# A change to a kernel

A Trainium2 kernel in raw Bass. Each change is traced through the code before it is run; then its result is given, and at the end why.

## The inputs

From the reference program:

~~~python
kernel_name = 'mk_metaformer_d1_conv_nhwc256_r2_ea769a'
~~~

The reference program's inputs, by name, type and shape:

~~~text
x: float32 [4, 64, 64, 128]
L0_conv_Wr: float32 [128, 32]
L0_conv_br: float32 [32]
L0_conv_gamma: float32 [32]
L0_conv_beta: float32 [32]
L0_conv_mean: float32 [32]
L0_conv_var: float32 [32]
L0_conv_Ws: float32 [32, 144]
L0_conv_bs: float32 [144]
L0_conv_Wi: float32 [128, 128]
L0_conv_bi: float32 [128]
L0_ffn_W_gat: float32 [128, 16]
L0_ffn_att_src: float32 [4, 4]
L0_ffn_att_dst: float32 [4, 4]
L0_ffn_b_gat: float32 [16]
L0_ffn_ln_gamma: float32 [16]
L0_ffn_ln_beta: float32 [16]
L0_ffn_W1: float32 [4, 128, 256]
L0_ffn_b1: float32 [4, 256]
L0_ffn_W2: float32 [4, 256, 128]
L0_ffn_b2: float32 [4, 128]
L0_ffn_edge_index: int32 [2, 524288]
~~~

## The kernel

This version passes the check below. Parts that the changes do not touch are left out, as marked.

~~~python
from contextlib import ExitStack
import concourse.bass as bass
from concourse import mybir
F32 = mybir.dt.float32
I32 = mybir.dt.int32
ALU = mybir.AluOpType
ACT = mybir.ActivationFunctionType
AX = mybir.AxisListType
P = 128
NB, NY, NX, C = 4, 64, 64, 128
M = NB * NY * NX
PAIRS = NB // 2
TILES = M // P
EDGES = 524288
COLS = EDGES // P
LOG_E, LOG_C = 19, 12
SRC_BITS = 14
SINK = M
KEY_BASE = 2 * M
DROPPED = 4 * M
KK, GROUPS = 9, 16
TAPS = KK * C
CR = 32
HEADS, EXPERTS, HID = 4, 4, 256
HE = HEADS * EXPERTS
ROW = HE + HEADS
NODE = ROW + HEADS
ST = 2 * HEADS + HE
QUARTER = COLS // 4
QUARTERS = (0, 2, 1, 3)
T = 64
MIN_STEPS = 3
MOST_SHARED = 6
BIG = 1.0e30
ROWS = 4
CHUNKS = NY // ROWS
TOK = ROWS * P
LV = 64
SKIP = float(1 << 20)
TR, FA = True, False
def some(n):
    return not isinstance(n, int) or n > 0
def metaformer_block(nc, x, Wr, br, gamma, beta, mean, var, Ws, bs, Wi, bi,
# ... lines 44 to 46 left out
    with ctx:
        def sb(name, shape, dt=F32, where=ctx):
            return where.enter_context(nc.sbuf_tensor("sb_" + name, shape, dt))
        def dram(name, shape, dt=F32):
            return nc.dram_tensor("scr_" + name, shape, dt, kind="Internal").ap()
        def sem(name):
            return ctx.enter_context(nc.semaphore(name))
        ds = bass.ds
        keys_d = dram("keys", [EDGES + COLS])
# ... lines 56 to 69 left out
        node = sb("node", [P, TILES, NODE])
        part = sb("part", [P, 1], I32)
        partf = sb("partf", [P, 1])
        sign_i = sb("sign_i", [P, LOG_E - LOG_C], I32)
        signs = sb("signs", [P, LOG_E - LOG_C])
        wr = sb("wr", [C, CR])
# ... lines 76 to 84 left out
        endT = sb("endT", [P, 2, P])
        endO = sb("endO", [P, 2, P])
        endG = sb("endG", [P, 4, TILES])
        posi = sb("posi", [P, 2, TILES], I32)
        cnt = sb("cnt", [P, 8])
        cnti = sb("cnti", [P, 4], I32)
        keys_at = sb("keys_at", [P, 1], I32)
        border_f = sb("border_f", [P, 2])
        border_at = sb("border_at", [P, 2], I32)
        keyb = sb("keyb", [P, 1 + 2 * T], I32)
        bank = [ctx.enter_context(nc.psum_tensor(f"bank{i}", [P, 512], F32)) for i in range(8)]
        early = ExitStack()
        xi = sb("xi", [P, (NY + 2) * 3 * C], F32, early)
        xa = sb("xa", [P, 2, ROWS, C], F32, early)
        xb = sb("xb", [P, 2, ROWS, C], F32, early)
        xn = sb("xn", [P, 2, ROWS, C], F32, early)
        xnT = sb("xnT", [C, 2, ROWS, P + 4], F32, early)
        rT = sb("rT", [CR + 1, 2, TOK], F32, early)
        wv = sb("wv", [P, 2, ROWS, KK * GROUPS], F32, early)
        prod2 = sb("prod", [P, 2 * TAPS], F32, early)
        prod = prod2[:, :]
        inv = sb("inv", [P, ROWS, C], F32, early)
        tn = sb("tn", [P, ROWS, C], F32, early)
# ... lines 108 to 111 left out
        rstd = sb("rstd", [P, 2, ROWS], F32, early)
        found = sb("found", [P, P * LV], F32, early)
        samples = sb("samples", [P, P], F32, early)
        target = sb("target", [P, 2, P], I32, early)
        rank1 = sb("rank1", [P, 2, P], F32, early)
        rank2 = sb("rank2", [P, 2, P], F32, early)
        row1 = sb("row1", [P, 2, P], I32, early)
        row2 = sb("row2", [P, 2, P], I32, early)
        lvl2 = sb("lvl2", [P, LV], F32, early)
        zero = sb("zero", [1, 1], F32, early)
        key_bufs = [xi[:, 0:COLS], xi[:, COLS:2 * COLS]]
        tmp_a, tmp_b = xi[:, 2 * COLS:3 * COLS], xi[:, 3 * COLS:4 * COLS]
        pos, quo, fit = (prod[:, 2 * TILES * k:2 * TILES * (k + 1)].rearrange("p (a t) -> p a t", a=2)
                         for k in range(3))
        quoi = prod[:, 6 * TILES:8 * TILES].bitcast(I32).rearrange("p (a t) -> p a t", a=2)
        nonempty = prod[:, 8 * TILES:9 * TILES].unsqueeze(1)
        early.close()
        srcs = sb("srcs", [P, 2, T], I32)
        step_i = sb("step_i", [P, 2, T], I32)
        no_offset = sb("no_offset", [P, T], I32)
        clsi = sb("clsi", [P, T + 1], I32)
        same = sb("same", [P, 2, T])
        reset = sb("reset", [P, 2, T])
        rows_g = sb("rows_g", [P, 2, T, ROW])
        dch = sb("dch", [P, 2, T, HEADS])
        df = sb("df", [P, T + 1, HEADS])
        score = sb("score", [P, T, HEADS])
        ex = sb("ex", [P, T, 2, HEADS])
        pv = sb("pv", [P, T, HE])
        state = sb("state", [P, 2, T + 1, ST])
        edge_i = sb("edge_i", [P, 10], I32)
        edge_f = sb("edge_f", [P, 12])
        adst0 = sb("adst0", [P, HEADS])
        chk = sb("chk", [1, 2, P], I32)
        chf = sb("chf", [1, 5, P])
        cprev = sb("cprev", [P, ST])
        fixs = sb("fixs", [P, ST])
        fixo = sb("fixo", [P, ST])
        fixe = sb("fixe", [P, 2, HEADS])
        endf = sb("endf", [P, 1])
        last_row = sb("last_row", [P, ROW])
        gat_p = sb("gat_p", [P, 3, HE])
        agg = sb("agg", [P, TILES, ST])
        one4 = sb("one4", [P, 4, TILES])
        gate = sb("gate", [P, TILES, EXPERTS])
        w1 = sb("w1", [C, EXPERTS, HID])
        w2 = sb("w2", [P, EXPERTS, 2, C])
        b1c = sb("b1c", [P, EXPERTS, 2])
        b2r = sb("b2r", [1, EXPERTS * C])
# ... lines 161 to 173 left out
        def sems(names):
            return [sem(n) for n in names.split()]
        (ident_zero, consts_made, dst_loaded, src_loaded, params_loaded, small_ready,
         bn_root, bn_ready, found_zero, zeros_stored) = sems(
            "ident_zero consts_made dst_loaded src_loaded params_loaded small_ready "
            "bn_root bn_ready found_zero zeros_stored")
        (phase_sorted, flipped, act_placed, keys_final, keys_stored, levels_stored,
         samples_loaded, ranked) = sems(
            "phase_sorted flipped act_placed keys_final keys_stored levels_stored "
            "samples_loaded ranked")
# ... lines 184 to 212 left out
        def pair_rows(t, q, i2, c):
            return t[2 * q + i2, ds(c * ROWS, ROWS), :, :].rearrange("r x f -> x r f")
        def by_tile(t, i):
            return t.rearrange("(q a y x) -> q y a x", q=PAIRS, a=2, x=NX)[i]
# ... lines 217 to 219 left out
        step_rows = keys_d.bitcast(I32).rearrange("(r k) -> r k", k=2 * T)
        out_v, x_v = out, x
        def over(row, n, where=1):
            v = row.unsqueeze(where)
            shape = list(v.shape)
            shape[where] = n
            return v.to_broadcast(shape)
        def sort_plan():
            steps, before = LOG_C * (LOG_C - 1) // 2 + 1 + LOG_C, []
            for k in range(LOG_C + 1, LOG_E + 1):
                before.append(steps % 2)
                steps += 1 + k - LOG_C
                before.append(steps % 2)
                steps += 1 + LOG_C
            return before, steps % 2
        key_before, key_at_end = sort_plan()
        sorted_keys = key_bufs[key_at_end]
        def params():
            col = [(bn[:, k:k + 1], v.unsqueeze(1)) for k, v in enumerate((br, gamma, beta, mean, var))]
            return col + [
                (wr[:, :], Wr), (ws[0:CR, :], Ws), (ws[CR:CR + 1, :], bs.unsqueeze(0)), (wi[:, :], Wi),
                (wgat[:, 0:HE], W_gat),
                (att[:, 0], att_src.rearrange("h e -> (h e)").partition_broadcast(P)),
                (att[:, 1], att_dst.rearrange("h e -> (h e)").partition_broadcast(P)),
            ] + [(bi3[j:j + 1, j * C:(j + 1) * C], bi.unsqueeze(0)) for j in range(3)]
        def late_params():
            return ([(gat_p[:, k], v.partition_broadcast(P)) for k, v in enumerate((b_gat, ln_gamma, ln_beta))]
                    + [(w1[:, e], W1[e]) for e in range(EXPERTS)]
                    + [(w2[:, e], W2[e].rearrange("(a p) f -> p a f", a=2)) for e in range(EXPERTS)]
                    + [(b2r[:, :], b2.rearrange("e f -> (e f)").unsqueeze(0))]
                    + [(b1c[:, e], b1[e].rearrange("(a p) -> p a", a=2)) for e in range(EXPERTS)])
        def more(i, n):
            return not isinstance(i, int) or i + n < PAIRS * CHUNKS
        def after(q, c, n):
            if isinstance(c, int) and c + n >= CHUNKS:
                return q + 1, c + n - CHUNKS
            return q, c + n
        def over_chunks(engine, step, first, end):
            half = CHUNKS // 2
            q, a, b = first // half, first % half, (end - 1) % half + 1
            lo, hi = max(a, 1 if q == 0 else 0), min(b, half - 2)
            if a < lo:
                for u in (0, 1):
                    step(q, a, u)
            if lo < hi:
                with engine.Fori(lo, hi) as c2:
                    for u in (0, 1):
                        step(q, c2, u)
            for c in range(2 * max(a, hi), 2 * b):
                step(q, c // 2, c % 2)
        halfway, ends_turn, all_chunks = CHUNKS // 2, CHUNKS // 2 + 2, CHUNKS
        def halves(ap, g):
            return ap.rearrange("p (h d l) -> p h d l", d=2, l=1 << g)
        block = ctx.enter_context(nc.Block())
        @block.sync
        def _(sp):
            def put(to, of, s):
                sp.dma_start(to, of).then_inc(s, 16)
# ... lines 278 to 283 left out
            def load_xa(q, c, u):
                for i2 in (0, 1):
                    put(xa[i2::2, u], pair_rows(x_v, q, i2, c), xa_in[u])
            def load_xb(q, c, u):
                for i2 in (0, 1):
                    put(xb[i2::2, u], pair_rows(x_v, q, i2, c), xb_in[u])
# ... lines 290 to 319 left out
            def store_nodes(q):
                sp.wait_ge(node_ready, CHUNKS * (q + 1))
                for i2 in (0, 1):
                    b = (2 * q + i2) * NY * NX
                    part_of = node[i2::2, q * NY:(q + 1) * NY]
                    put(node_d[b:b + NY * NX].rearrange("(y x) f -> x y f", x=NX),
                        part_of[:, :, 0:ROW], node_stored)
                    put(adst_d[b:b + NY * NX].rearrange("(y x) f -> x y f", x=NX),
                        part_of[:, :, ROW:NODE], node_stored)
            def turn_ends(k):
                sp.wait_ge(ranked, 4 * k + 5)
                put(ends_d[k, 1:M + 1].rearrange("(p c) -> p c", p=P), ends[:, k], ends_stored)
                if k == 0:
# ... lines 333 to 350 left out
            steps = sp.value_load(cnti[0:1, 0:1], min_val=MIN_STEPS, max_val=COLS // (2 * T))
            sp.wait_ge(border_found, 48)
            put(borders_d, edge_i[:, 0:2], border_stored)
            sp.wait_ge(border_stored, 16)
# ... lines 355 to 365 left out
            def edge_step(k):
                for u in (0, 1):
                    if some(k):
                        sp.wait_ge(dch_used[u], k)
                    put(dch[:, u], starts_runs[:, ds((2 * k + u) * T, T)], dch_in[u])
                for u in (0, 1):
                    sp.wait_ge(state_ready, 2 * k + u + 1)
                    put(state_runs[:, ds((2 * k + u) * T, T)], state[:, u, 1:], state_out[u])
# ... lines 374 to 390 left out
            def store_step(q, c4, b):
                g, turn = CHUNKS * q + 4 * c4 + b, CHUNKS // 4 * q + c4
                sp.wait_ge(mixed, g + 1)
                for i2 in (0, 1):
                    put(pair_rows(out_v, q, i2, 4 * c4 + b),
                        x2_in[i2::2, b].rearrange("p (r f) -> p r f", f=C), out_stored[b])
                if more(g, 4):
                    put(hid_y[:, b], y_d[ds(g + 4, 1)].squeeze(0), tokens_in[b])
                    sp.wait_ge(out_stored[b], 32 * (turn + 1))
                    put(x2_in[:, b], x2_d[ds(g + 4, 1)].squeeze(0), tokens_in[b])
# ... lines 401 to 409 left out
        def _(pool):
            pool.memset(ident[:, :], 0.0).then_inc(ident_zero, 1)
            pool.memset(valid[:, :, :], 1.0).then_inc(ident_zero, 1)
            pool.memset(bi3[:, :], 0.0).then_inc(ident_zero, 1)
            pool.iota(part[:, :], pattern=[[0, 1]], base=0, channel_multiplier=1).then_inc(consts_made, 1)
            for k in (0, 1):
                pool.iota(target[:, k], pattern=[[1, P]], base=1 + KEY_BASE + k * SINK,
                          channel_multiplier=P).then_inc(consts_made, 1)
            pool.wait_ge(ident_zero, 3)
            pool.affine_select(out=ident[:, :], in_=ident[:, :], compare_op=ALU.not_equal, fill=1.0,
                               base=0, pattern=[[-1, P]], channel_multiplier=1).then_inc(consts_made, 1)
            pool.affine_select(out=valid[:, :, :], in_=valid[:, :, :], compare_op=ALU.not_equal,
                               fill=0.0, base=0, pattern=[[1, NX], [0, 2]],
                               channel_multiplier=NX).then_inc(ident_zero, 1)
            pool.wait_ge(ident_zero, 4)
            pool.affine_select(out=valid[:, :, :], in_=valid[:, :, :], compare_op=ALU.not_equal,
                               fill=0.0, base=-(3 * NX - 1), pattern=[[1, NX], [0, 2]],
                               channel_multiplier=NX).then_inc(consts_made, 1)
            pool.memset(found[:, :], 0.0).then_inc(found_zero, 1)
            pool.wait_ge(found_zero, 1)
            for flat in (starts_d, state_d):
                flat = flat.rearrange("(p c) h -> p (c h)", p=P)
                for k in range(0, flat.shape[1], P * LV):
                    pool.dma_start(flat[:, k:k + P * LV], found[:, :]).then_inc(zeros_stored, 16)
            zeros = COLS * (HEADS + ST) // (P * LV)
            def gather(to, table, index, s, bound=None):
                kw = {} if bound is None else dict(bounds_check=bound, oob_is_err=False)
                pool.indirect_dma_start(to, None, table, bass.IndirectOffsetOnAxis(ap=index, axis=0),
                                        **kw).then_inc(s, 16)
            def scatter(table, index, of, s, bound):
                pool.indirect_dma_start(table, bass.IndirectOffsetOnAxis(ap=index, axis=0), of, None,
                                        bounds_check=bound, oob_is_err=False).then_inc(s, 16)
            pool.wait_ge(levels_stored, 32)
            pool.wait_ge(keys_stored, 32)
            for n in range(8):
                level, k, h = n // 2 % 2, n // 4, n % 2
                pool.wait_ge(ranked, max(1, n))
                table, index = (level2_d, row1) if level == 0 else (key_rows, row2)
                for c in range(h * P // 2, (h + 1) * P // 2):
                    gather(found[:, c * LV:(c + 1) * LV], table, index[:, k, c:c + 1], rows_found[h])
            pool.wait_ge(counted, 1)
            gather(keyb[:, 1:], step_rows, keys_at[:, :], keys_in)
            pool.wait_ge(grid_ready, 1)
            pool.wait_ge(zeros_stored, 16 * zeros)
            for t in range(TILES):
                if t % ROWS == 0:
                    pool.wait_ge(node_ready, t // ROWS + 1)
                scatter(starts_d, posi[:, 1, t:t + 1], node[:, t, ROW:NODE], starts_scattered, EDGES - 1)
            pool.wait_ge(prev_zero, 1)
            one_key = keys_d.bitcast(I32).unsqueeze(1)
            pool.memset(no_offset[:, :], 0).then_inc(consts_made, 1)
            pool.wait_ge(consts_made, 6)
            pool.wait_ge(keys_in, 16)
            gather(edge_i[:, 0:1], step_rows, keys_at[:, :], border_found)
            gather(edge_i[:, 1:2], one_key, border_at[:, 0:1], border_found)
            gather(edge_i[:, 2:3], one_key, border_at[:, 1:2], border_found, EDGES - 1)
            pool.wait_ge(border_ready, 1)
            pool.wait_ge(node_stored, 16 * 8)
            gather(adst0[:, :], adst_d, edge_i[:, 6:7], adst0_loaded)
            gather(endf[:, :], ends_d[0].unsqueeze(1), edge_i[:, 8:9], end_found)
            steps = pool.value_load(cnti[0:1, 0:1], min_val=MIN_STEPS, max_val=COLS // (2 * T))
            with pool.Fori(0, steps) as k:
                for u in (0, 1):
                    pool.wait_ge(sources_ready, 2 * k + u + 1)
                    pool.tensor_tensor(step_i[:, u], srcs[:, u], no_offset[:, :], ALU.add)
                    pool.drain()
                    if u == 1:
                        gather(keyb[:, 1:], step_rows, keys_at[:, :], keys_in)
                    for j in range(T):
                        gather(rows_g[:, u, j], node_d, step_i[:, u, j:j + 1], rows_in[u])
            pool.wait_ge(end_found, 16)
            pool.wait_ge(fix_placed, 1)
            pool.wait_ge(cprev_loaded, 16)
            gather(fixs[:, :], state_d, edge_i[:, 7:8], fix_got, EDGES - 1)
            pool.wait_ge(fix_ready, 1)
            scatter(state_d, edge_i[:, 7:8], fixo[:, :], fix_stored, EDGES - 1)
            pool.wait_ge(fix_stored, 16)
            pool.wait_ge(agg_cleared, 1)
            for t in range(TILES):
                gather(agg[:, t], state_d, posi[:, 0, t:t + 1], agg_got[t // (TILES // 2)], EDGES - 1)
        @block.tensor
        def _(pe):
            pe.wait_ge(consts_made, 5)
            for n in range(2 * (LOG_E - LOG_C)):
                src = key_bufs[key_before[n]]
# ... lines 495 to 503 left out
            def turn_conv(i, u):
                pe.wait_ge(normed1, i + 1)
                if some(i):
                    pe.wait_ge(xnT_ready, i)
                for r in range(ROWS):
                    last = pe.transpose(bank[0][:, r * P:(r + 1) * P], xn[:, u, r], ident[:, :])
                last.then_inc(turned1, 1)
# ... lines 511 to 532 left out
            def turn_tokens(i):
                pe.wait_ge(normed2, i + 1)
                if some(i):
                    pe.wait_ge(tnT_ready, i)
                for r in range(ROWS):
                    last = pe.transpose(bank[6][:, r * P:(r + 1) * P], tn[:, r], ident[:, :])
                last.then_inc(turned2, 1)
            def node_products(i, u):
                pe.wait_ge(tnT_ready, i + 1)
                if some(i):
                    pe.wait_ge(node_ready, i)
                for r in range(ROWS):
                    last = pe.matmul(bank[7][:, r * NODE:(r + 1) * NODE], tnT[:, u, r * P:(r + 1) * P],
                                     wgat[:, :], start=TR, stop=TR)
                last.then_inc(node_psum, 1)
            def chunk_products(q, c2, u):
                i = CHUNKS * q + 2 * c2 + u
                if some(i):
                    turn_tokens(i - 1)
                if more(i, 2):
                    turn_conv(i + 2, u)
                if some(i):
                    node_products(i - 1, 1 - u)
                if more(i, 2):
                    conv_products(i + 2, u)
# ... lines 558 to 560 left out
            def turn_ends(k):
                pe.wait_ge(ends_ordered, k + 1)
                pe.wait_ge(node_ready, PAIRS * CHUNKS if k else 2 * ends_turn - 1)
                for a in (0, 1):
                    last = pe.transpose(bank[7][:, (2 + a) * P:(3 + a) * P], endO[:, a], ident[:, :])
                last.then_inc(ends_turned, 1)
                pe.wait_ge(ends_taken, k + 1)
# ... lines 568 to 627 left out
            def first_root(i):
                act.wait_ge(stats1, i + 1)
                act.activation(sd[:, 0], mv[:, 0, :, 1], ACT.Sqrt, bias=eps[:, 0:1]).then_inc(root1, 1)
            def take_conv(i, u):
                act.wait_ge(turned1, i + 1)
                if some(i - 1):
                    act.wait_ge(w_psum, i - 1)
                act.activation(xnT[:, u, :, 2:P + 2], bank[0][:, :].rearrange("p (r t) -> p r t", t=P),
                               ACT.Copy).then_inc(xnT_ready, 1)
# ... lines 637 to 649 left out
            def weight_copies(i, u):
                act.wait_ge(w_psum, i + 1)
                if some(i - 1):
                    act.wait_ge(conv_done, i - 1)
                for b in (0, 1):
                    last = act.activation(wv[:, u, 2 * b:2 * b + 2].rearrange("p r k -> p (r k)"),
                                          bank[2 + b][:, 0:2 * KK * GROUPS], ACT.Copy)
                last.then_inc(w_ready, 1)
            def second_root(i):
                act.wait_ge(conv_done, i + 1)
                act.activation(sd[:, 1], mv[:, 1, :, 1], ACT.Sqrt, bias=eps[:, 1:2]).then_inc(root2, 1)
            def take_tokens(i, u, turn):
                act.wait_ge(turned2, i + 1)
                if some(i - 1):
                    act.wait_ge(node_psum, i - 1)
                if some(turn):
                    act.wait_ge(tnT_out[u], 16 * turn)
                act.activation(tnT[:, u], bank[6][:, :], ACT.Copy).then_inc(tnT_ready, 1)
            def node_copies(i):
                act.wait_ge(node_psum, i + 1)
                act.activation(node[:, ds(ROWS * i, ROWS)].rearrange("p r f -> p (r f)"),
                               bank[7][:, 0:ROWS * NODE], ACT.Copy).then_inc(node_ready, 1)
# ... lines 672 to 692 left out
            def take_ends(k):
                act.wait_ge(ends_turned, k + 1)
                act.activation(endG[:, 2 * k:2 * k + 2].rearrange("p a t -> p (a t)"),
                               bank[7][:, 2 * P:4 * P], ACT.Copy).then_inc(ends_taken, 1)
# ... lines 697 to 723 left out
            def edge_exponentials(k, u):
                act.wait_ge(scored, 2 * k + u + 1)
                act.activation(ex[:, :, :, :], ex[:, :, :, :], ACT.Exp).then_inc(weighed, 1)
# ... lines 727 to 759 left out
        def _(dve):
            flush = dve.drain
            dve.wait_ge(consts_made, 5)
            for k in range(LOG_E - LOG_C):
                dve.tensor_scalar(sign_i[:, k:k + 1], part[:, :], k, 1,
                                  ALU.logical_shift_right, ALU.bitwise_and)
            dve.tensor_copy(partf[:, :], part[:, :])
            for k, v in enumerate((1e-6, 1e-5, 1e-3)):
                dve.memset(eps[:, k:k + 1], v)
            dve.memset(zero[:, :], 0.0)
            dve.memset(keyb[:, 0:1], 0)
            for k in (0, 1):
                dve.tensor_scalar(target[:, k], target[:, k], SRC_BITS, None, ALU.logical_shift_left)
            flush()
            dve.tensor_scalar(signs[:, :], sign_i[:, :], -2.0, 1.0, ALU.mult, ALU.add).then_inc(small_ready, 1)
            dve.wait_ge(dst_loaded, 16)
            dve.wait_ge(src_loaded, 16)
            dst, src = key_bufs[0].bitcast(I32), key_bufs[1].bitcast(I32)
            cls, gone = tmp_a.bitcast(I32), tmp_b.bitcast(I32)
            dve.tensor_scalar(src, src, 0, M - 1, ALU.max, ALU.min)
            dve.tensor_scalar(gone, dst, M, DROPPED, ALU.is_ge, ALU.mult)
            flush()
            dve.tensor_scalar(dst, dst, M, None, ALU.min)
            dve.tensor_scalar(cls, src, M - 1, SINK, ALU.is_ge, ALU.mult)
            flush()
            dve.scalar_tensor_tensor(out=dst, in0=dst, scalar=KEY_BASE, in1=cls, op0=ALU.add, op1=ALU.add)
            flush()
            dve.tensor_tensor(dst, dst, gone, ALU.max)
            flush()
            dve.tensor_scalar(dst, dst, SRC_BITS, None, ALU.logical_shift_left)
            flush()
            dve.tensor_tensor(dst, dst, src, ALU.bitwise_or)
# ... lines 792 to 811 left out
            def merge(bits, dir_bit):
                for j in bits[:-1]:
                    compare(j, dir_bit)
                    bufs.reverse()
                    flush()
                for quarter in QUARTERS:
                    compare(bits[-1], dir_bit, quarter).then_inc(phase_sorted, 1)
                bufs.reverse()
# ... lines 820 to 862 left out
            assert bufs[0] is sorted_keys
            dve.tensor_copy(lvl2[:, :], sorted_keys[:, LV - 1:COLS:LV]).then_inc(keys_final, 1)
            dve.wait_ge(params_loaded, 16 * len(params()))
            for k in (0, 1):
                dve.tensor_tensor(prod[:, k * HE:(k + 1) * HE], att[:, k], wgat[:, 0:HE], ALU.mult)
            dve.wait_ge(bn_root, 1)
            dve.reciprocal(bn[:, 5:6], bn[:, 5:6])
            flush()
            for k in (0, 1):
                dve.tensor_reduce(wgat[:, HE + k * HEADS:HE + (k + 1) * HEADS],
                                  prod[:, k * HE:(k + 1) * HE].rearrange("p (h e) -> p h e", e=EXPERTS), AX.X, ALU.add)
            dve.tensor_tensor(bn[:, 5:6], bn[:, 5:6], bn[:, 1:2], ALU.mult)
            dve.tensor_tensor(bn[:, 6:7], bn[:, 0:1], bn[:, 3:4], ALU.subtract)
            flush()
            dve.tensor_tensor(bn[:, 6:7], bn[:, 6:7], bn[:, 5:6], ALU.mult)
            flush()
            dve.tensor_tensor(bn[:, 6:7], bn[:, 6:7], bn[:, 2:3], ALU.add).then_inc(bn_ready, 1)
            dve.wait_ge(samples_loaded, 16)
            dve.wait_ge(zeros_stored, 16 * (COLS * (HEADS + ST) // (P * LV)))
            half = P * LV // P
            for k in (0, 1):
                tg = target[:, k].bitcast(F32)
                for s in range(P // half):
                    v = found[:, :].rearrange("p (c s) -> p c s", s=P)
                    dve.tensor_tensor(v, over(samples[:, :], half), over(tg[:, s * half:(s + 1) * half], P, 2),
                                      ALU.is_lt)
                    flush()
                    dve.tensor_reduce(rank1[:, k, s * half:(s + 1) * half], v, AX.X, ALU.add)
                    flush()
            dve.tensor_scalar(rank1[:, :], rank1[:, :], float(P - 1), None, ALU.min)
            flush()
            dve.tensor_copy(row1[:, :], rank1[:, :]).then_inc(ranked, 1)
            def rank(n):
                level, k, h = n // 2 % 2, n // 4, n % 2
                cols = slice(h * P // 2, (h + 1) * P // 2)
                tg = target[:, k, cols].bitcast(F32)
                v = found[:, h * P // 2 * LV:(h + 1) * P // 2 * LV].rearrange("p (c s) -> p c s", s=LV)
                dve.wait_ge(rows_found[h], 16 * P // 2 * (n // 2 + 1))
                dve.tensor_tensor(v, v, over(tg, LV, 2), ALU.is_lt)
                flush()
                dve.tensor_reduce(rank2[:, k, cols], v, AX.X, ALU.add)
                flush()
                if level == 0:
                    dve.tensor_scalar(rank2[:, k, cols], rank2[:, k, cols], float(LV - 1), None, ALU.min)
                    flush()
                    dve.scalar_tensor_tensor(out=rank1[:, k, cols], in0=rank1[:, k, cols], scalar=float(LV),
                                             in1=rank2[:, k, cols], op0=ALU.mult, op1=ALU.add)
                    flush()
                    dve.tensor_copy(row2[:, k, cols], rank1[:, k, cols]).then_inc(ranked, 1)
                else:
                    dve.scalar_tensor_tensor(out=ends[:, k, cols], in0=rank1[:, k, cols], scalar=float(LV),
                                             in1=rank2[:, k, cols], op0=ALU.mult, op1=ALU.add).then_inc(ranked, 1)
            dve.wait_ge(keys_stored, 32)
            dve.wait_ge(levels_stored, 32)
# ... lines 917 to 922 left out
            def statistics(k, rows, done):
                for r in range(ROWS):
                    dve.bn_stats(stats[:, k, r], rows(r))
                flush()
                for r in range(ROWS):
                    last = dve.bn_aggr(mv[:, k, r], stats[:, k, r])
                last.then_inc(done, 1)
            def first_stats(i, u, turn):
                dve.wait_ge(xa_in[u], 32 * (turn + 1))
                statistics(0, lambda r: xa[:, u, r], stats1)
            def first_norm(i, u):
                dve.wait_ge(root1, i + 1)
                dve.reciprocal(rstd[:, 0], sd[:, 0])
                flush()
                if some(i - 1):
                    dve.wait_ge(turned1, i - 1)
                for r in range(ROWS):
                    last = dve.tensor_scalar(xn[:, u, r], xa[:, u, r], mv[:, 0, r, 0:1],
                                             rstd[:, 0, r:r + 1], ALU.subtract, ALU.mult)
                last.then_inc(normed1, 1)
            def involve(c, u, r):
                patch = xi[:, ds((ROWS * c + r) * 3 * C, TAPS)]
                dve.tensor_tensor(prod[:, r % 2 * TAPS:(r % 2 + 1) * TAPS].rearrange("p (g f k) -> p g f k", g=GROUPS, k=KK),
                                  patch.rearrange("p (g f k) -> p g f k", g=GROUPS, k=KK),
                                  over(wv[:, u, r].rearrange("p (g k) -> p g k", k=KK), C // GROUPS, 2),
                                  ALU.mult)
                flush()
                dve.tensor_reduce(inv[:, r], prod[:, r % 2 * TAPS:(r % 2 + 1) * TAPS].rearrange("p (o k) -> p o k", k=KK),
                                  AX.X, ALU.add)
            def second_norm(i, u):
                dve.wait_ge(root2, i + 1)
                dve.reciprocal(rstd[:, 1], sd[:, 1])
                flush()
                if some(i):
                    dve.wait_ge(turned2, i)
                for r in range(ROWS):
                    last = dve.tensor_scalar(tn[:, r], xb[:, u, r], mv[:, 1, r, 0:1],
                                             rstd[:, 1, r:r + 1], ALU.subtract, ALU.mult)
                last.then_inc(normed2, 1)
# ... lines 962 to 978 left out
                statistics(1, lambda r: xb[:, u, r], conv_done)
            def c_(k):
                return cnt[:, k:k + 1]
            def order_ends(k):
                dve.wait_ge(ends_loaded, 16 * (5 + 4 * k))
                for a in (0, 1):
                    last = dve.tensor_copy(endO[:, a].rearrange("p (x a) -> p a x", a=2),
                                           endT[:, a].rearrange("p (a x) -> p a x", a=2))
                last.then_inc(ends_ordered, 1)
            def find_positions():
                dve.wait_ge(ends_taken, 1)
                per_step = float(2 * T * P)
                dve.tensor_scalar(cnti[:, 0:1], c_(0), 1.0 / per_step, None, ALU.mult)
                flush()
                dve.tensor_copy(c_(2), cnti[:, 0:1])
                flush()
                dve.scalar_tensor_tensor(out=c_(3), in0=c_(2), scalar=per_step, in1=c_(0), op0=ALU.mult, op1=ALU.is_lt)
                flush()
                dve.tensor_tensor(c_(2), c_(2), c_(3), ALU.add)
                flush()
                dve.tensor_scalar(c_(4), c_(2), 1.0, per_step, ALU.subtract, ALU.mult)
                flush()
                dve.tensor_tensor(c_(3), c_(4), c_(0), ALU.is_ge)
                flush()
                dve.tensor_tensor(c_(2), c_(2), c_(3), ALU.subtract)
                flush()
                dve.tensor_scalar(c_(2), c_(2), float(MIN_STEPS), None, ALU.max)
                flush()
                dve.tensor_scalar(c_(4), c_(2), float(2 * T), None, ALU.mult)
                flush()
                dve.tensor_scalar(c_(5), c_(4), -1.0, float(COLS), ALU.mult, ALU.add)
                dve.reciprocal(c_(6), c_(4))
                dve.tensor_copy(cnti[:, 0:1], c_(2))
                dve.tensor_scalar(cnti[:, 2:3], c_(2), float(MOST_SHARED + 1), -1.0, ALU.min, ALU.add)
                dve.tensor_scalar(cnti[:, 3:4], c_(2), float(MOST_SHARED + 1), -2.0, ALU.min, ALU.add)
                dve.tensor_scalar(keys_at[:, :], partf[:, :], c_(2), None, ALU.mult)
                dve.tensor_scalar(border_f[:, 0:1], partf[:, :], 1.0, c_(4), ALU.add, ALU.mult)
                dve.tensor_scalar(border_f[:, 1:2], partf[:, :], c_(4), None, ALU.mult)
                dve.tensor_scalar(c_(7), partf[:, :], 0.0, SKIP, ALU.is_equal, ALU.mult)
                flush()
                dve.tensor_scalar(border_at[:, 0:1], border_f[:, 0:1], -1.0, None, ALU.add)
                dve.scalar_tensor_tensor(out=border_at[:, 1:2], in0=border_f[:, 1:2], scalar=-1.0, in1=c_(7),
                                         op0=ALU.add, op1=ALU.add).then_inc(counted, 1)
                dve.tensor_tensor(nonempty[:, 0], endG[:, 0], endG[:, 1], ALU.is_gt)
                dve.tensor_scalar(pos[:, 0], endG[:, 0], 1.0, None, ALU.subtract)
                dve.tensor_copy(pos[:, 1], endG[:, 1])
                flush()
                dve.tensor_scalar(quoi[:, :], pos[:, :], c_(6), None, ALU.mult)
                flush()
                dve.tensor_copy(quo[:, :], quoi[:, :])
                flush()
                dve.scalar_tensor_tensor(out=fit[:, :], in0=quo[:, :], scalar=c_(4), in1=pos[:, :], op0=ALU.mult, op1=ALU.is_gt)
                flush()
                dve.tensor_tensor(quo[:, :], quo[:, :], fit[:, :], ALU.subtract)
                flush()
                dve.tensor_scalar(fit[:, :], quo[:, :], 1.0, c_(4), ALU.add, ALU.mult)
                flush()
                dve.tensor_tensor(fit[:, :], fit[:, :], pos[:, :], ALU.is_le)
                flush()
                dve.tensor_tensor(quo[:, :], quo[:, :], fit[:, :], ALU.add)
                flush()
                dve.scalar_tensor_tensor(out=pos[:, :], in0=quo[:, :], scalar=c_(5), in1=pos[:, :], op0=ALU.mult, op1=ALU.add)
                flush()
                dve.scalar_tensor_tensor(out=pos[:, :], in0=pos[:, :], scalar=-SKIP,
                                         in1=over(nonempty[:, 0], 2), op0=ALU.add, op1=ALU.mult)
                flush()
                dve.tensor_scalar(posi[:, :], pos[:, :], SKIP, None, ALU.add).then_inc(grid_ready, 1)
            for u in (0, 1):
                first_stats(u, u, 0)
                first_norm(u, u)
            first_stats(2, 0, 1)
            slots = (0, 2, 4, 6, 8, 9, 11, 12, 14)
            for n in range(8):
                over_chunks(dve, conv_step, slots[n], slots[n + 1])
                rank(n)
                if n == 4:
                    order_ends(0)
                if n == 5:
                    find_positions()
                    flush()
            over_chunks(dve, conv_step, slots[8], all_chunks)
            second_norm(PAIRS * CHUNKS - 1, 1)
            dve.memset(edge_i[:, 2:3], 0).then_inc(prev_zero, 1)
            dve.memset(ones[:, :], 1.0).then_inc(ones_ready, 1)
            def new_sources(k, u):
                if u == 0:
                    dve.wait_ge(keys_in, 16 * (k + 1))
                dve.tensor_scalar(srcs[:, u], keyb[:, 1 + u * T:1 + (u + 1) * T], M - 1, None, ALU.bitwise_and)
                dve.tensor_scalar(clsi[:, :], keyb[:, u * T:1 + (u + 1) * T], SRC_BITS, None, ALU.logical_shift_right)
                if u == 1:
                    dve.tensor_copy(keyb[:, 0:1], keyb[:, 2 * T:])
                    dve.tensor_scalar(keys_at[:, :], keys_at[:, :], 1, None, ALU.add)
                flush()
                dve.tensor_tensor(same[:, u], clsi[:, 1:], clsi[:, :T], ALU.is_equal)
                flush()
                dve.tensor_scalar(reset[:, u], same[:, u], -1.0, BIG, ALU.add, ALU.mult).then_inc(sources_ready, 1)
            order_ends(1)
            dve.wait_ge(border_found, 48)
            dve.wait_ge(border_loaded, 16)
            dve.tensor_scalar(edge_i[:, 3:6], edge_i[:, 0:3], SRC_BITS, None, ALU.logical_shift_right)
            dve.tensor_scalar(chk[:, :], chk[:, :], SRC_BITS, None, ALU.logical_shift_right)
            flush()
            def e_(k):
                return edge_f[:, k:k + 1]
            dve.tensor_scalar(edge_f[:, 0:3], edge_i[:, 3:6], float(-KEY_BASE), None, ALU.add)
            dve.tensor_copy(chf[:, 0:2], chk[:, :])
            flush()
            dve.tensor_scalar(edge_i[:, 8:9], e_(0), 1.0, float(M), ALU.add, ALU.min)
            dve.tensor_scalar(edge_i[:, 6:7], e_(0), float(M - 1), None, ALU.min).then_inc(border_ready, 1)
            for u in (0, 1):
                new_sources(0, u)
            def heads(v):
                return v.rearrange("p t (h e) -> p t h e", e=EXPERTS)
            n_sink, lone = one4[:, 2], one4[:, 3]
            a_src, a_dst, h_all = node[:, :, HE:ROW], node[:, :, ROW:NODE], node[:, :, 0:HE]
            dve.wait_ge(late_loaded, 16 * (1 + len(late_params())))
            dve.tensor_tensor(hx[:, 0], a_src, a_dst, ALU.add)
            dve.tensor_tensor(hx[:, 1], a_dst, over(last_row[:, HE:ROW], TILES), ALU.add)
            dve.wait_ge(ends_taken, 2)
            dve.tensor_tensor(n_sink, endG[:, 2], endG[:, 3], ALU.subtract)
            flush()
            for k in (0, 1):
                dve.scalar_tensor_tensor(out=hx[:, k], in0=hx[:, k], scalar=0.2, in1=hx[:, k],
                                         op0=ALU.mult, op1=ALU.max)
            dve.tensor_scalar(lone, n_sink, 0.0, -BIG, ALU.is_equal, ALU.mult)
            flush()
            dve.tensor_tensor(hx[:, 1], hx[:, 1], over(lone, HEADS, 2), ALU.add)
            flush()
            dve.tensor_tensor(hx[:, 2], hx[:, 0], hx[:, 1], ALU.max)
# ... lines 1108 to 1111 left out
            dve.wait_ge(own_weighed, 1)
            dve.tensor_tensor(hx[:, 1], hx[:, 1], over(n_sink, HEADS, 2), ALU.mult)
            dve.tensor_tensor(heads(wide[:, 0]), heads(h_all), over(hx[:, 0], EXPERTS, 3), ALU.mult)
            dve.wait_ge(node_stored, 16 * 8)
            dve.wait_ge(starts_scattered, 16 * TILES)
            dve.tensor_copy(a_src, hx[:, 2])
            flush()
            dve.tensor_tensor(heads(wide[:, 1]), heads(over(last_row[:, 0:HE], TILES)),
                              over(hx[:, 1], EXPERTS, 3), ALU.mult)
            dve.tensor_tensor(a_dst, hx[:, 0], hx[:, 1], ALU.add)
# ... lines 1122 to 1190 left out
            flush()
            dve.tensor_tensor(che[:, :, 0], che[:, :, 0], over(chf[:, 4], HEADS, 2), ALU.add).then_inc(chain_scored, 1)
            dve.wait_ge(chain_weighed, 1)
            dve.tensor_tensor(chp[:, :, 0:HEADS], tails[:, :, HEADS:2 * HEADS], che[:, :, 1], ALU.mult)
# ... lines 1195 to 1219 left out
            flush()
            dve.tensor_scalar(edge_i[:, 7:8], e_(7), SKIP, None, ALU.add).then_inc(fix_placed, 1)
            dve.memset(agg[:, :, 0:HEADS], -BIG)
            dve.memset(agg[:, :, HEADS:ST], 0.0).then_inc(agg_cleared, 1)
# ... lines 1224 to 1285 left out
                def pick(scores, best, chosen, taken):
                    dve.tensor_reduce(best, scores, AX.X, ALU.max)
                    dve.memset(taken, 1.0)
                    flush()
                    dve.tensor_tensor(chosen, scores, over(best, EXPERTS, 2), ALU.is_equal)
                    flush()
                    for e in range(EXPERTS):
                        dve.tensor_tensor(chosen[:, :, e], chosen[:, :, e], taken, ALU.mult)
                        flush()
                        if e < EXPERTS - 1:
                            dve.tensor_tensor(taken, taken, chosen[:, :, e], ALU.subtract)
                            flush()
# ... lines 1298 to 1315 left out
            def mix(g, b, turn):
                dve.wait_ge(tokens_in[b], 32 * (turn + 1))
                for e in range(EXPERTS):
                    for r in range(ROWS):
                        acc = x2_in[:, b, r * C:(r + 1) * C]
                        last = dve.scalar_tensor_tensor(
                            out=acc, in0=hid_y[:, b, (r * EXPERTS + e) * C:(r * EXPERTS + e + 1) * C],
                            scalar=gate[:, ds(ROWS * g + r, 1), e], in1=acc, op0=ALU.mult, op1=ALU.add)
                    if e < EXPERTS - 1:
                        flush()
                last.then_inc(mixed, 1)
# ... lines 1327 to 1331 left out
_NAMES = ['x', 'L0_conv_Wr', 'L0_conv_br', 'L0_conv_gamma', 'L0_conv_beta', 'L0_conv_mean',
# ... lines 1333 to 1336 left out
def kernel(**inputs):
# ... lines 1338 to 1342 left out
    for name in _NAMES:
        a = np.ascontiguousarray(inputs[name])
        arrays[f"in_{name}"] = a
        args.append(nc.dram_tensor(f"in_{name}", a.shape, mybir.dt.from_np(a.dtype),
                                   kind="ExternalInput").ap())
    out = nc.dram_tensor("out_x", (NB, NY, NX, C), F32, kind="ExternalOutput").ap()
# ... lines 1349 to 1352 left out
~~~

## The check

Each version is built for the chip and then run in the instruction-level simulator with its race detector on. The run must end, and the outputs must be finite and agree with the reference within bounds. A version can fail by a data race, a semaphore race, a deadlock, NaN or inf, wrong values, a read of memory that it has not written, or a refusal by the build. The simulator fills memory that was never written with NaN and refuses most reads of bytes that still belong to an earlier tile.

## Change 1, to the kernel above

~~~diff
--- before.py
+++ after.py
@@ -91,6 +91,16 @@
         keys_at = sb("keys_at", [P, 1], I32)
         border_f = sb("border_f", [P, 2])
         border_at = sb("border_at", [P, 2], I32)
+        srcs = sb("srcs", [P, 2, T], I32)
+        step_i = sb("step_i", [P, 2, T], I32)
+        no_offset = sb("no_offset", [P, T], I32)
+        clsi = sb("clsi", [P, T + 1], I32)
+        same = sb("same", [P, 2, T])
+        reset = sb("reset", [P, 2, T])
+        edge_i = sb("edge_i", [P, 10], I32)
+        edge_f = sb("edge_f", [P, 12])
+        adst0 = sb("adst0", [P, HEADS])
+        endf = sb("endf", [P, 1])
         keyb = sb("keyb", [P, 1 + 2 * T], I32)
         bank = [ctx.enter_context(nc.psum_tensor(f"bank{i}", [P, 512], F32)) for i in range(8)]
         early = ExitStack()
@@ -126,12 +136,6 @@
         quoi = prod[:, 6 * TILES:8 * TILES].bitcast(I32).rearrange("p (a t) -> p a t", a=2)
         nonempty = prod[:, 8 * TILES:9 * TILES].unsqueeze(1)
         early.close()
-        srcs = sb("srcs", [P, 2, T], I32)
-        step_i = sb("step_i", [P, 2, T], I32)
-        no_offset = sb("no_offset", [P, T], I32)
-        clsi = sb("clsi", [P, T + 1], I32)
-        same = sb("same", [P, 2, T])
-        reset = sb("reset", [P, 2, T])
         rows_g = sb("rows_g", [P, 2, T, ROW])
         dch = sb("dch", [P, 2, T, HEADS])
         df = sb("df", [P, T + 1, HEADS])
@@ -139,16 +143,12 @@
         ex = sb("ex", [P, T, 2, HEADS])
         pv = sb("pv", [P, T, HE])
         state = sb("state", [P, 2, T + 1, ST])
-        edge_i = sb("edge_i", [P, 10], I32)
-        edge_f = sb("edge_f", [P, 12])
-        adst0 = sb("adst0", [P, HEADS])
         chk = sb("chk", [1, 2, P], I32)
         chf = sb("chf", [1, 5, P])
         cprev = sb("cprev", [P, ST])
         fixs = sb("fixs", [P, ST])
         fixo = sb("fixo", [P, ST])
         fixe = sb("fixe", [P, 2, HEADS])
-        endf = sb("endf", [P, 1])
         last_row = sb("last_row", [P, ROW])
         gat_p = sb("gat_p", [P, 3, HE])
         agg = sb("agg", [P, TILES, ST])
@@ -449,20 +449,19 @@
                     gather(found[:, c * LV:(c + 1) * LV], table, index[:, k, c:c + 1], rows_found[h])
             pool.wait_ge(counted, 1)
             gather(keyb[:, 1:], step_rows, keys_at[:, :], keys_in)
+            pool.memset(no_offset[:, :], 0).then_inc(consts_made, 1)
+            pool.wait_ge(prev_zero, 1)
+            one_key = keys_d.bitcast(I32).unsqueeze(1)
+            gather(edge_i[:, 0:1], step_rows, keys_at[:, :], border_found)
+            gather(edge_i[:, 1:2], one_key, border_at[:, 0:1], border_found)
+            gather(edge_i[:, 2:3], one_key, border_at[:, 1:2], border_found, EDGES - 1)
             pool.wait_ge(grid_ready, 1)
             pool.wait_ge(zeros_stored, 16 * zeros)
             for t in range(TILES):
                 if t % ROWS == 0:
                     pool.wait_ge(node_ready, t // ROWS + 1)
                 scatter(starts_d, posi[:, 1, t:t + 1], node[:, t, ROW:NODE], starts_scattered, EDGES - 1)
-            pool.wait_ge(prev_zero, 1)
-            one_key = keys_d.bitcast(I32).unsqueeze(1)
-            pool.memset(no_offset[:, :], 0).then_inc(consts_made, 1)
             pool.wait_ge(consts_made, 6)
-            pool.wait_ge(keys_in, 16)
-            gather(edge_i[:, 0:1], step_rows, keys_at[:, :], border_found)
-            gather(edge_i[:, 1:2], one_key, border_at[:, 0:1], border_found)
-            gather(edge_i[:, 2:3], one_key, border_at[:, 1:2], border_found, EDGES - 1)
             pool.wait_ge(border_ready, 1)
             pool.wait_ge(node_stored, 16 * 8)
             gather(adst0[:, :], adst_d, edge_i[:, 6:7], adst0_loaded)
@@ -768,6 +767,7 @@
                 dve.memset(eps[:, k:k + 1], v)
             dve.memset(zero[:, :], 0.0)
             dve.memset(keyb[:, 0:1], 0)
+            dve.memset(edge_i[:, 2:3], 0).then_inc(prev_zero, 1)
             for k in (0, 1):
                 dve.tensor_scalar(target[:, k], target[:, k], SRC_BITS, None, ALU.logical_shift_left)
             flush()
@@ -879,19 +879,19 @@
             dve.tensor_tensor(bn[:, 6:7], bn[:, 6:7], bn[:, 2:3], ALU.add).then_inc(bn_ready, 1)
             dve.wait_ge(samples_loaded, 16)
             dve.wait_ge(zeros_stored, 16 * (COLS * (HEADS + ST) // (P * LV)))
-            half = P * LV // P
-            for k in (0, 1):
+            def first_level(k, first, end, space):
                 tg = target[:, k].bitcast(F32)
-                for s in range(P // half):
-                    v = found[:, :].rearrange("p (c s) -> p c s", s=P)
-                    dve.tensor_tensor(v, over(samples[:, :], half), over(tg[:, s * half:(s + 1) * half], P, 2),
-                                      ALU.is_lt)
-                    flush()
-                    dve.tensor_reduce(rank1[:, k, s * half:(s + 1) * half], v, AX.X, ALU.add)
-                    flush()
-            dve.tensor_scalar(rank1[:, :], rank1[:, :], float(P - 1), None, ALU.min)
-            flush()
-            dve.tensor_copy(row1[:, :], rank1[:, :]).then_inc(ranked, 1)
+                n = space.shape[1] // P
+                v = space.rearrange("p (c s) -> p c s", s=P)
+                for c in range(first, end, n):
+                    dve.tensor_tensor(v, over(samples[:, :], n), over(tg[:, c:c + n], P, 2), ALU.is_lt)
+                    flush()
+                    dve.tensor_reduce(rank1[:, k, c:c + n], v, AX.X, ALU.add)
+                    flush()
+                dve.tensor_scalar(rank1[:, k, first:end], rank1[:, k, first:end], float(P - 1), None, ALU.min)
+                flush()
+                return dve.tensor_copy(row1[:, k, first:end], rank1[:, k, first:end])
+            first_level(0, 0, P, found[:, :]).then_inc(ranked, 1)
             def rank(n):
                 level, k, h = n // 2 % 2, n // 4, n % 2
                 cols = slice(h * P // 2, (h + 1) * P // 2)
@@ -985,6 +985,28 @@
                     last = dve.tensor_copy(endO[:, a].rearrange("p (x a) -> p a x", a=2),
                                            endT[:, a].rearrange("p (a x) -> p a x", a=2))
                 last.then_inc(ends_ordered, 1)
+            def new_sources(k, u):
+                if u == 0:
+                    dve.wait_ge(keys_in, 16 * (k + 1))
+                dve.tensor_scalar(srcs[:, u], keyb[:, 1 + u * T:1 + (u + 1) * T], M - 1, None, ALU.bitwise_and)
+                dve.tensor_scalar(clsi[:, :], keyb[:, u * T:1 + (u + 1) * T], SRC_BITS, None, ALU.logical_shift_right)
+                if u == 1:
+                    dve.tensor_copy(keyb[:, 0:1], keyb[:, 2 * T:])
+                    dve.tensor_scalar(keys_at[:, :], keys_at[:, :], 1, None, ALU.add)
+                flush()
+                dve.tensor_tensor(same[:, u], clsi[:, 1:], clsi[:, :T], ALU.is_equal)
+                flush()
+                dve.tensor_scalar(reset[:, u], same[:, u], -1.0, BIG, ALU.add, ALU.mult).then_inc(sources_ready, 1)
+            def e_(k):
+                return edge_f[:, k:k + 1]
+            def borders():
+                dve.wait_ge(border_found, 48)
+                dve.tensor_scalar(edge_i[:, 3:6], edge_i[:, 0:3], SRC_BITS, None, ALU.logical_shift_right)
+                flush()
+                dve.tensor_scalar(edge_f[:, 0:3], edge_i[:, 3:6], float(-KEY_BASE), None, ALU.add)
+                flush()
+                dve.tensor_scalar(edge_i[:, 8:9], e_(0), 1.0, float(M), ALU.add, ALU.min)
+                dve.tensor_scalar(edge_i[:, 6:7], e_(0), float(M - 1), None, ALU.min).then_inc(border_ready, 1)
             def find_positions():
                 dve.wait_ge(ends_taken, 1)
                 per_step = float(2 * T * P)
@@ -1051,42 +1073,27 @@
             for n in range(8):
                 over_chunks(dve, conv_step, slots[n], slots[n + 1])
                 rank(n)
+                if n < 3:
+                    flush()
+                    first_level(1, 48 * n, min(48 * (n + 1), P), prod[:, 0:16 * P])
+                    flush()
                 if n == 4:
                     order_ends(0)
                 if n == 5:
                     find_positions()
                     flush()
+            borders()
+            for u in (0, 1):
+                new_sources(0, u)
+            flush()
             over_chunks(dve, conv_step, slots[8], all_chunks)
             second_norm(PAIRS * CHUNKS - 1, 1)
-            dve.memset(edge_i[:, 2:3], 0).then_inc(prev_zero, 1)
             dve.memset(ones[:, :], 1.0).then_inc(ones_ready, 1)
-            def new_sources(k, u):
-                if u == 0:
-                    dve.wait_ge(keys_in, 16 * (k + 1))
-                dve.tensor_scalar(srcs[:, u], keyb[:, 1 + u * T:1 + (u + 1) * T], M - 1, None, ALU.bitwise_and)
-                dve.tensor_scalar(clsi[:, :], keyb[:, u * T:1 + (u + 1) * T], SRC_BITS, None, ALU.logical_shift_right)
-                if u == 1:
-                    dve.tensor_copy(keyb[:, 0:1], keyb[:, 2 * T:])
-                    dve.tensor_scalar(keys_at[:, :], keys_at[:, :], 1, None, ALU.add)
-                flush()
-                dve.tensor_tensor(same[:, u], clsi[:, 1:], clsi[:, :T], ALU.is_equal)
-                flush()
-                dve.tensor_scalar(reset[:, u], same[:, u], -1.0, BIG, ALU.add, ALU.mult).then_inc(sources_ready, 1)
             order_ends(1)
-            dve.wait_ge(border_found, 48)
             dve.wait_ge(border_loaded, 16)
-            dve.tensor_scalar(edge_i[:, 3:6], edge_i[:, 0:3], SRC_BITS, None, ALU.logical_shift_right)
             dve.tensor_scalar(chk[:, :], chk[:, :], SRC_BITS, None, ALU.logical_shift_right)
             flush()
-            def e_(k):
-                return edge_f[:, k:k + 1]
-            dve.tensor_scalar(edge_f[:, 0:3], edge_i[:, 3:6], float(-KEY_BASE), None, ALU.add)
             dve.tensor_copy(chf[:, 0:2], chk[:, :])
-            flush()
-            dve.tensor_scalar(edge_i[:, 8:9], e_(0), 1.0, float(M), ALU.add, ALU.min)
-            dve.tensor_scalar(edge_i[:, 6:7], e_(0), float(M - 1), None, ALU.min).then_inc(border_ready, 1)
-            for u in (0, 1):
-                new_sources(0, u)
             def heads(v):
                 return v.rearrange("p t (h e) -> p t h e", e=EXPERTS)
             n_sink, lone = one4[:, 2], one4[:, 3]
~~~

### Trace

1. Hunks in order.
 - Ten tensors (`srcs`, `step_i`, `no_offset`, `clsi`, `same`, `reset`, `edge_i`, `edge_f`, `adst0`, `endf`) move from behind `early.close()` to the persistent part.
 - Pool: the `no_offset` memset (`consts_made`), the `prev_zero` wait and three `edge_i` gathers (`border_found`) move ahead of `grid_ready`. `pool.wait_ge(keys_in, 16)` goes.
 - DVE: the `edge_i[:, 2:3]` memset (`prev_zero`) moves to the start.
 - DVE: ranking becomes `first_level`. k = 0 stays in `found`. k = 1 runs in `prod[:, 0:2048]` after `rank(0)`, `rank(1)` and `rank(2)`.
 - DVE: `borders()` and `new_sources(0, u)` run before the last conv segment (`border_ready`, `sources_ready`). `border_loaded` and `chk` stay behind.

2. Space. The moved bytes per partition are 512+512+256+260+512+512+40+48+16+4 = 2672. The printed early tensors come to about 178.9 KB and the printed persistent ones to roughly 23 KB, against about 208 KiB usable by the Trainium skill's SBUF page. Some allocations are left out, so the total cannot be formed. The printed figures leave room for 2672.

3. Aliasing of the moved buffers. After conv pair 13, DVE writes `edge_i`, `edge_f`, `srcs`, `clsi`, `same` and `reset`, while `xi` is still read by `involve`. In the old place `srcs` lay at the start of `xi`. In the new place none of them shares bytes with `early`. Pool's `no_offset` and the gathered `edge_i` are also safe.

4. `first_level(0, 0, P, found)`. n = 8192/128 = 64, so c = 0 and 64. Each trip writes `rank1[:, 0, c:c+64]`, then comes the clamp, a flush and the copy into `row1[:, 0]`, which raises `ranked` to 1. `samples_loaded` and `zeros_stored` are still waited before. Pool's n = 0 and 1 gathers read only `row1[:, 0]`.

5. `first_level(1, ...)`. n = 16. Loop n=0 gives c = 0, 16, 32; n=1 gives c = 48, 64, 80; n=2 gives first 96, end min(144,128) = 128, so c = 96, 112. Columns 0..127 are covered once. The span of 2048 floats fits in `prod` (2304).

6. Is `row1[:, 1]` ready when Pool uses it? `ranked` is 1 after the first level, 2 after `rank(0)`, 3 after `rank(1)`, 4 after `rank(2)`, 5 after `rank(3)`. Pool's n = 4 waits for 4 and reads columns 0..63. Those are written in slices 0..47 and 48..95, before `rank(2)` starts and with a flush behind them. Pool's n = 5 waits for 5 and reads columns 64..127. The slice 96..127 comes after `rank(2)` but before `rank(3)`, again flushed. Every read column is covered.

7. `prod` sharing. `involve` writes and reads `prod` on DVE. A `flush()` stands before `first_level(1, ...)` and another after it, so neither neighbour overlaps. `target[:, 1]` is shifted once at the start and `samples` has no printed later writer. `rank(0..3)` touch only `rank1[:, 0]`. `rank(4)` is the first reader of `rank1[:, 1]`, complete by then.

8. Are `border_at` and `keys_at` finished when Pool reads them after `counted` alone? `keys_at` has a flush before the counting instruction. `border_at[:, 0:1]` is the instruction directly before the one with `.then_inc(counted, 1)`. The Trainium skill's PSUM page says the VectorE queue is strict FIFO and that engine-attached updates fire on completion. The kernel signals the last of several independent writes the same way at `normed1`. Closed by that in-order increment.

9. Gathers into `edge_i`. `prev_zero` comes from the column 2 memset, so partition 0's skipped index (SKIP beyond EDGES-1) leaves 0 there. `keys_stored` 32 was waited earlier, so the table exists. The largest `border_at[:, 0]` is 128*COLS-1 = EDGES-1, in bounds.

10. Does the lost `keys_in` wait matter? The two gathers with index `keys_at` only read it, and their destinations differ. DVE adds 1 to `keys_at` in `new_sources(0, 1)`, after `border_found` 48 and `keys_in` 16. Both gathers are complete then. The next `keyb` gather follows `sources_ready` 2, so `keys_in` reaches 32 only after the first wait.

11. Semaphores. `consts_made` is 5 from the constants and 6 from `no_offset`. Pool reaches that memset only after `counted`, which depends on DVE having passed its wait for 5 and, by `ends_taken`, on PE work behind its own. `prev_zero`, `border_found` and `border_ready` keep their totals.

12. Deadlock? DVE waits in `borders()` for 48. Pool needs `ranked` 7 (`rank(5)`), `counted` (`find_positions` at n = 5) and `prev_zero`, none behind `borders()`. Pool's wait for `node_ready` now stands after these gathers. No cycle.

13. Who used late `sources_ready` or `prev_zero` as proof that conv was over? Pool's first `rows_g` gather writes bytes of `xi`. Pool first waits `node_stored` 16*8 = 128, eight DMAs, the last four behind `node_ready` 32. That count needs `tnT_ready` 32, `turned2` 32 and `normed2` 32, the final `second_norm`. `involve` has ended by then. Closed.

14. SP is the same question. `sp.wait_ge(border_found, 48)` formerly implied the end of conv and can now pass with four chunks left. The load of `chk` follows it, and `chk` lies about 33 KB into `xi`. The printed `store_nodes(1)` waits for `node_ready` 32, which would supply the order, but its call and the lines around `value_load` and after `border_stored` are left out. No printed line shows a load getting ahead. The first `dch` load has the same character.

15. Reads after the move. `edge_i[:, 3:6]` is flushed before `edge_f[:, 0:3]`, flushed again before `e_(0)`. SP reads columns 0:2, which nobody rewrites. `chf[:, 0:2]` lost the flush directly behind it, but the `n_sink` flush stands before any printed use. `keyb[:, 0:1]` is zeroed early, read by u = 0, flushed, then replaced by u = 1.

16. Forecast. No certain fault is found. The riskiest new accesses are the early `sources_ready`, closed for Pool by `pool.wait_ge(node_stored, 16 * 8)`, and the `row1[:, 1]` slices, closed by the `ranked` counts of step 6. The remaining doubt is SP's earlier passage of `border_found` into bytes of `xi`, which would be a data race. Passing is the likelier outcome.

Verdict before the run: it passes the check (chance of passing: 73 in 100).

### Result

The version passed the check.

## Why change 1 passed

A near version failed with a data race:

~~~text
RaceCondition: Single-core race (core 0)
READ(sb_row1) without proper synchronization with prior op WRITE(sb_row1) which is DVE instruction #1520, but this READ is only synchronized with DVE instructions through #1514.
Prior Instruction I-9243 : DVE TensorCopy out=[dt.int32@sb_row1_set+224:[[256, 128], [1, 32]]] in=[dt.float32@sb_rank1_set+224:[[256, 128], [1, 32]]] 
[cut]
~~~

From that version to this one:

~~~diff
--- before.py
+++ after.py
@@ -1074,7 +1074,7 @@
                 over_chunks(dve, conv_step, slots[n], slots[n + 1])
                 rank(n)
-                if n < 4:
-                    flush()
-                    first_level(1, n * P // 4, (n + 1) * P // 4, prod[:, 0:16 * P])
+                if n < 3:
+                    flush()
+                    first_level(1, 48 * n, min(48 * (n + 1), P), prod[:, 0:16 * P])
                     flush()
                 if n == 4:
~~~

The easiest place to break is the second half of `row1[:, 1]`. For n = 5, Pool executes `pool.wait_ge(ranked, max(1, n))` and gathers with columns 64 to 127. `ranked` is 1 after `first_level(0, 0, P, found[:, :])`, and `rank(0)` to `rank(3)` raise it to 2, 3, 4 and 5. The copies that `first_level(1, ...)` makes into `row1[:, 1]` raise nothing, so each is published only by a later increment on DVE.

In this version `if n < 3:` with `48 * n, min(48 * (n + 1), P)` writes columns 0-47, 48-95 and 96-127 after `rank(0)`, `rank(1)` and `rank(2)`. The last copy, followed by `flush()`, precedes the fifth increment, made by `rank(3)`. Pool's n = 4 wait for 4 likewise covers columns 0-63, written before `rank(2)`.

The near version used four slices of 32 and wrote 96-127 after `rank(3)`, behind the increment that releases Pool. Its message names a TensorCopy at `sb_row1_set+224` with 32 elements: 224 = 128 + 96, so k = 1, columns 96-127. The read is synchronized only through DVE #1514, while the write is #1520. The reader is not named; it is likely the n = 5 gathers. The deciding rule comes from the code's `ranked` counts and the message.

On a chip. No chip run of this version is shown, and a pass in the simulator leaves that open.

The trace in hindsight. Step 6 decided it: it set the slice 96..127 "after `rank(2)` but before `rank(3)`" against the wait for 5, exactly what the near version broke. Step 2 is false in two figures: the printed early tensors are "about 178.9 KB", but add to 178,596 bytes; the printed persistent ones are "roughly 23 KB", but add to 18,184, or 20,856 with the moved 2672. Step 7 is false in "`rank(4)` is the first reader of `rank1[:, 1]`": the clamp and the copy inside `first_level` read it earlier. Step 14 rested on left-out SP lines; the pass settles its doubt for the simulator only, and which unseen line gives the order stays unknown. The space doubt of step 2 is settled by the build. Step 11's account of `ends_taken` rested partly on left-out lines.

To carry over. When a table's production is split into slices between existing semaphore increments, list for each reader the columns it takes and the count it waits for, and check that the last slice covering those columns is written before the increment that reaches that count.
